# A change to a kernel

A Trainium2 kernel in raw Bass. Each change is traced through the code before it is run; then its result is given, and at the end why.

## The inputs

From the reference program:

~~~python
kernel_name = 'mk_dlrm_tower_d1_rec_r8_e8b203'
~~~

The reference program's inputs, by name, type and shape:

~~~text
dense_ctx: float32 [512, 16]
ids: int32 [512, 48]
tbl_0: float32 [1250, 32]
tbl_1: float32 [125000, 32]
tbl_2: float32 [125000, 32]
tbl_3: float32 [1000, 32]
tbl_4: float32 [125000, 32]
tbl_5: float32 [1000, 32]
tbl_6: float32 [12500, 32]
tbl_7: float32 [1000, 32]
tbl_8: float32 [1250, 32]
tbl_9: float32 [12500, 32]
tbl_10: float32 [1250, 32]
tbl_11: float32 [125000, 32]
tbl_12: float32 [1250, 32]
tbl_13: float32 [1000, 32]
tbl_14: float32 [12500, 32]
tbl_15: float32 [1000, 32]
tbl_16: float32 [1250, 32]
tbl_17: float32 [1000, 32]
tbl_18: float32 [1250, 32]
tbl_19: float32 [1250, 32]
tbl_20: float32 [1250, 32]
tbl_21: float32 [1000, 32]
tbl_22: float32 [12500, 32]
tbl_23: float32 [125000, 32]
tbl_24: float32 [1000, 32]
tbl_25: float32 [12500, 32]
tbl_26: float32 [1000, 32]
tbl_27: float32 [125000, 32]
tbl_28: float32 [1000, 32]
tbl_29: float32 [1000, 32]
tbl_30: float32 [1250, 32]
tbl_31: float32 [12500, 32]
tbl_32: float32 [12500, 32]
tbl_33: float32 [12500, 32]
tbl_34: float32 [1250, 32]
tbl_35: float32 [12500, 32]
tbl_36: float32 [12500, 32]
tbl_37: float32 [1000, 32]
tbl_38: float32 [1250, 32]
tbl_39: float32 [12500, 32]
tbl_40: float32 [1250, 32]
tbl_41: float32 [1250, 32]
tbl_42: float32 [1250, 32]
tbl_43: float32 [1000, 32]
tbl_44: float32 [1250, 32]
tbl_45: float32 [12500, 32]
tbl_46: float32 [12500, 32]
tbl_47: float32 [1250, 32]
W_top1: float32 [208, 512]
b_top1: float32 [512]
W_top2: float32 [512, 256]
b_top2: float32 [256]
W_top3: float32 [256, 1]
L0_rec_W0: float32 [2304, 128]
L0_rec_b0: float32 [128]
L0_rec_W1: float32 [3072, 128]
L0_rec_b1: float32 [128]
~~~

## The kernel

This version passes the check below.

~~~python
import numpy as np
from contextlib import ExitStack
import concourse.bass as bass
from concourse import mybir
F32 = mybir.dt.float32
F32R = mybir.dt.float32r
I32 = mybir.dt.int32
ALU = mybir.AluOpType
ACT = mybir.ActivationFunctionType
AX = mybir.AxisListType
B, F, K, C = 512, 48, 32, 128
HID = C // 2
DENSE = 16
N1, N2 = 512, 256
P = 128
NBLK = B // P
KT = 4
COLS = KT * P
TILES = B * K // COLS
U, V = 8, 16
NA = F // U
NBX, NBY = F // V, HID // V
MIX = NA
SHIFTS = U // 2 + 1
RIGHT = [("x", 1), ("x", 2), ("x", 0), ("x", "mix"), ("y", 0), ("y", 1), ("y", 2), ("y", 3)]
NG, NGX, NGY = len(RIGHT), NBX + 1, NBY
BANKS = 4
assert NGX % BANKS == 0 and NGY % BANKS == 0
PAIRS0 = [((0, 0), (0, 1)), ((0, 1), (2, 3)), ((1, 1), (0, 1)), ((1, 1), (2, 4)), ((2, 3), (0, MIX))]
PAIRS1 = [((NGX + b, NGX + b), (2 * i, 2 * i + 1)) for b in range(NBY) for i in range(NA // 2)]
PAIRS = PAIRS0 + PAIRS1
NP0, NP1, NP = len(PAIRS0), len(PAIRS1), len(PAIRS)
FIRST = [min(j for j in range(NP) if g in PAIRS[j][0]) for g in range(NG)]
LAST = [max(j for j in range(NP) if g in PAIRS[j][0]) for g in range(NG)]
KIND = "PDPNPDPNPDPNPDPNP"
assert len(KIND) == NP
SPLIT = [j for j in range(NP) if KIND[j] != "N"]
NATIVE = [j for j in range(NP) if KIND[j] == "N"]
RING = 6
SLOT = [j % RING for j in range(NP0)] + [j % RING for j in range(NP1)]
assert NP0 <= RING and NP1 % RING == 0
GATHERS_PER_STEP = 7
LOOP_FROM = 5
assert LOOP_FROM % 2 == 1 and TILES % 2 == 0
PE_TRANSPOSE = 3
PE_LEFT = {MIX: 9, 0: 10, 1: 11, 2: 13, 3: 13, 4: 15, 5: 15}
PE_RIGHT = [13, 14, 16, 16, 1, 4, 7, 10]
ACT_ROWS = 0
ACT_HIGH_X = 6
ACT_LEFT = {MIX: 10, 0: 14, 1: 14, 2: 16, 3: 16, 4: NP, 5: NP}
ACT_RELU0 = 8
ACT_RELU1 = 3
DVE_LOW_Y = 9
DVE_LOW_X = 7
DVE_SUM1 = 5
DVE_SUM0 = 1
DVE_LATE = 1
LEFT_ORDER = [MIX, 0, 1, 2, 3, 4, 5]
PICK_RIGHT = {0: NA + 1, 1: NA + 2, 2: NA + 3, 3: NA + 4, "mix": NA + 5}
NPICK = NA + 6
def pair_index(s, j):
    if isinstance(s, int):
        if s == 0:
            return j
        if s == TILES:
            return NP * s - NP1 + j - NP0
    return s * NP + (j - NP1)
def count(kinds, s, j):
    n0 = sum(1 for x in range(NP0) if KIND[x] in kinds)
    n1 = sum(1 for x in range(NP0, NP) if KIND[x] in kinds)
    here = sum(1 for x in range(j + 1) if KIND[x] in kinds)
    if isinstance(s, int):
        if s == 0:
            return here
        if s == TILES:
            here -= n0
    return s * (n0 + n1) + (here - n1)
def group_index(s, g):
    if isinstance(s, int):
        if s == 0:
            return g
        if s == TILES:
            return NG * s - NGY + g - NGX
    return s * NG + (g - NGY)
def before(s, j, here):
    at = s if isinstance(s, int) else LOOP_FROM
    x, y = at, j
    while x >= 0:
        y -= 1
        if y < 0:
            x, y = x - 1, NP - 1
        if x >= 0 and present(x, y) and here(y):
            return pair_index(s, j) - (pair_index(at, j) - pair_index(x, y) - 1)
    return None
def present(s, j):
    if isinstance(s, int):
        return 0 <= s <= TILES and not (s == 0 and j >= NP0) and not (s == TILES and j < NP0)
    return True
def steps(engine, step):
    for s in range(-1, LOOP_FROM):
        step(s, s // 2, s % 2)
    with engine.Fori(0, (TILES - 1 - LOOP_FROM) // 2) as i:
        step(i * 2 + LOOP_FROM, i + LOOP_FROM // 2, 1)
        step(i * 2 + LOOP_FROM + 1, i + LOOP_FROM // 2 + 1, 0)
    for s in (TILES - 1, TILES):
        step(s, s // 2, s % 2)
def has(s, lo, hi):
    return not isinstance(s, int) or lo <= s <= hi
def build(nc, ids, dense, tables, w0, b0, w1, b1, wt1, bt1, wt2, bt2, wt3, pick_c, mix_rows_c, factors_c, out):
    with ExitStack() as ctx:
        def sb(name, shape, dt):
            return ctx.enter_context(nc.sbuf_tensor(name, shape, dt))
        def pb(name, shape, dt):
            return ctx.enter_context(nc.psum_tensor(name, shape, dt))
        def sem(name):
            return ctx.enter_context(nc.semaphore(name))
        mix_rows = sb("mix_rows", [P, 2], I32)
        factors = sb("factors", [P, 2], F32)
        idx = sb("idx", [P, NBLK, F], I32)
        rows = sb("rows", [P, F, NBLK * K], F32)
        rows_t = sb("rows_t", [P, KT, P], F32)
        ident = sb("ident", [P, P], F32)
        pick = sb("pick", [P, NPICK, P], F32R)
        xs = sb("xs", [P, COLS], F32R)
        left = sb("left", [P, 2 * NA + 1, COLS], F32)
        y = sb("y", [P, 2, COLS], F32)
        ys = sb("ys", [P, 2, COLS], F32R)
        z = sb("z", [P, 2, COLS], F32)
        prod = sb("prod", [P, RING, 2, COLS], F32)
        prod_hi = sb("prod_hi", [P, RING, 2, COLS], F32R)
        prod_lo = sb("prod_lo", [P, RING, 2, COLS], F32R)
        w_full = sb("w_full", [P, max(1, len(NATIVE)), 2, C], F32)
        w_hi = sb("w_hi", [P, len(SPLIT), 2, C], F32R)
        w_lo = sb("w_lo", [P, len(SPLIT), 2, C], F32R)
        sums0 = sb("sums0", [P, TILES // 2, P], F32)
        sums1 = sb("sums1", [P, TILES // 2, P], F32)
        bias0 = sb("bias0", [P, 1], F32)
        bias1 = sb("bias1", [P, 1], F32)
        top1 = sb("top1", [P, 2, N1], F32)
        top2 = sb("top2", [P, N1 // P, N2], F32)
        top3 = sb("top3", [P, N2 // P], F32)
        tbias1 = sb("tbias1", [P, N1 // P], F32)
        tbias2 = sb("tbias2", [P, N2 // P], F32)
        dense_in = sb("dense_in", [P, NBLK, DENSE], F32)
        h_in = sb("h_in", [P, 2, B], F32)
        h1 = left[:, 0:N1 // P, :]
        h2 = left[:, NA:NA + N2 // P, :]
        y_out = z[0:1, 0, :]
        pick_f = sums1[:, 0:NPICK, :]
        w0_fg = prod[:, 0:3].rearrange("p r e c -> p (r e c)")[:, 0:NA * NBX * C] \
            .rearrange("p (a b c) -> p a b c", a=NA, b=NBX)
        w0_gf = prod[:, 3:6].rearrange("p r e c -> p (r e c)")[:, 0:NA * NBX * C] \
            .rearrange("p (a b c) -> p a b c", a=NA, b=NBX)
        w1_fh = left[:, 0:NA].rearrange("p a c -> p (a c)").rearrange("p (a b c) -> p a b c", a=NA, b=NBY)
        w0_mix = left[:, NA, 0:2 * C].rearrange("p (o c) -> p o c", o=2)
        def weight(j):
            found = []
            for g, a in zip(*PAIRS[j]):
                of, b = RIGHT[g]
                found.append(w0_mix[:, 0, :] if a == MIX else (w0_fg if of == "x" else w1_fh)[:, a, b, :])
            return found
        acc0 = pb("acc0", [P, COLS], F32)
        acc1 = pb("acc1", [P, COLS], F32)
        right = pb("right", [P, BANKS, COLS], F32)
        stage = pb("stage", [P, 2, COLS], F32)
        ids_in = sem("ids_in")
        gathered = [sem(f"gathered{m}") for m in range(NBLK)]
        w_in = sem("w_in")
        mix_in = sem("mix_in")
        mix_w_in = sem("mix_w_in")
        factors_in = sem("factors_in")
        pick_in = sem("pick_in")
        small_in = sem("small_in")
        dense_inn = sem("dense_inn")
        consts = sem("consts")
        picks = sem("picks")
        pad0 = sem("pad0")
        w_sum = sem("w_sum")
        w_his = sem("w_his")
        w_los = sem("w_los")
        dense_t = sem("dense_t")
        dense_c = sem("dense_c")
        zeroed = sem("zeroed")
        tile_in = sem("tile_in")
        rows_t_ready = sem("rows_t_ready")
        transposed = sem("transposed")
        x_hi = sem("x_hi")
        x_lo = sem("x_lo")
        left_made = sem("left_made")
        left_ready = sem("left_ready")
        right_ready = sem("right_ready")
        multiplied = sem("multiplied")
        hi_ready = sem("hi_ready")
        lo_by_dve = sem("lo_by_dve")
        lo_by_pool = sem("lo_by_pool")
        contracted = sem("contracted")
        y_ready = sem("y_ready")
        y_hi = sem("y_hi")
        y_lo = sem("y_lo")
        z_ready = sem("z_ready")
        summed0 = sem("summed0")
        summed1 = sem("summed1")
        h_ready = sem("h_ready")
        top_mm = sem("top_mm")
        top_act = sem("top_act")
        stored = sem("stored")
        block = ctx.enter_context(nc.Block())
        W_DMAS = U * (2 * NBX + NBY)
        def load_weight(engine, dst, src, u, b):
            engine.dma_start(dst[V * u:V * (u + 1), :, b, :], src[u, b]).then_inc(w_in, 16)
        @block.sync
        def _(sp):
            sp.dma_start(idx[:], ids.rearrange("(m p) f -> p m f", p=P)).then_inc(ids_in, 16)
            sp.dma_start(mix_rows[:], mix_rows_c).then_inc(mix_in, 16)
            sp.dma_start(factors[:], factors_c).then_inc(factors_in, 16)
            sp.dma_start(pick_f, pick_c).then_inc(pick_in, 16)
            for u in range(U):
                for b in range(NBX):
                    load_weight(sp, w0_fg, w0.rearrange("(a u b v) c -> u b v a c", a=NA, u=U, b=NBX), u, b)
                    load_weight(sp, w0_gf, w0.rearrange("(b v a u) c -> u b v a c", b=NBX, v=V, a=NA), u, b)
            sp.dma_start(bias0[:], b0.rearrange("(p o) -> p o", o=1)).then_inc(small_in, 16)
            sp.dma_start(bias1[:], b1.rearrange("(p o) -> p o", o=1)).then_inc(small_in, 16)
            sp.dma_start(tbias1[:], bt1.rearrange("(p n) -> p n", p=P)).then_inc(small_in, 16)
            sp.dma_start(tbias2[:], bt2.rearrange("(p n) -> p n", p=P)).then_inc(small_in, 16)
            sp.dma_start(top3[:], wt3.rearrange("(p n) o -> p (n o)", p=P)).then_inc(small_in, 16)
            sp.dma_start(top2[:], wt2.rearrange("(p n) c -> p n c", p=P)).then_inc(small_in, 16)
            sp.dma_start(top1[:, 1, :], wt1[HID:HID + P, :]).then_inc(small_in, 16)
            sp.dma_start(dense_in[:], dense.rearrange("(m p) d -> p m d", p=P)).then_inc(dense_inn, 16)
            sp.wait_ge(zeroed, 1)
            sp.dma_start(top1[HID:P, 0, :], wt1[0:HID, :]).then_inc(small_in, 16)
            sp.dma_start(top1[0:DENSE, 0, :], wt1[HID + P:HID + P + DENSE, :]).then_inc(small_in, 16)
            sp.wait_ge(top_act, 3)
            sp.dma_start(out.rearrange("b o -> o b"), y_out).then_inc(stored, 16)
            sp.wait_ge(stored, 16)
        @block.gpsimd
        def _(pool):
            def gather(m, f):
                nc.gpsimd.indirect_dma_start(
                    rows[:, f, m * K:(m + 1) * K], None, tables[f],
                    bass.IndirectOffsetOnAxis(ap=idx[:, m, f:f + 1], axis=0)).then_inc(gathered[m], 16)
            pool.wait_ge(ids_in, 16)
            nc.gpsimd.memset(ident[:], 0.0).then_inc(consts, 1)
            pool.wait_ge(consts, 1)
            nc.gpsimd.affine_select(out=ident[:], in_=ident[:], compare_op=ALU.not_equal, fill=1.0, base=0,
                                    pattern=[[-1, P]], channel_multiplier=1).then_inc(consts, 1)
            pool.wait_ge(mix_in, 16)
            for f in range(F):
                gather(0, f)
                if f in (8, 9):
                    nc.gpsimd.indirect_dma_start(
                        w0_mix[:, f - 8, :], None, w0,
                        bass.IndirectOffsetOnAxis(ap=mix_rows[:, f - 8:f - 7], axis=0)).then_inc(mix_w_in, 16)
            def step(s, gathers=()):
                pairs = [j for j in range(NP) if KIND[j] == "P" and present(s, j)]
                gathers = list(gathers)
                for j in pairs:
                    for m, f in gathers[:1]:
                        gather(m, f)
                    gathers = gathers[1:]
                    pool.wait_ge(hi_ready, count("DP", s, j))
                    nc.gpsimd.tensor_tensor(prod_lo[:, SLOT[j]], prod[:, SLOT[j]],
                                            prod_hi[:, SLOT[j]].bitcast(F32), ALU.subtract) \
                        .then_inc(lo_by_pool, 1)
                for m, f in gathers:
                    gather(m, f)
            def admit():
                pool.sem_inc(tile_in, 1)
            pool.wait_ge(gathered[0], 16 * F)
            for t in range(P // (KT * NBLK)):
                admit()
            tiles_per_block = TILES // NBLK
            queue = [(m, f) for m in range(1, NBLK) for f in range(F)]
            last_gather_step = (NBLK - 1) * tiles_per_block
            for s in range(last_gather_step):
                m = s // tiles_per_block + 1
                mine = [q for q in queue if q[0] == m][:GATHERS_PER_STEP]
                queue = [q for q in queue if q not in mine]
                step(s, mine)
                if s % tiles_per_block == tiles_per_block - 2:
                    pool.wait_ge(gathered[m], 16 * F)
                    for t in range(tiles_per_block):
                        admit()
            assert not queue
            with pool.Fori(last_gather_step, TILES) as s:
                step(s)
            step(TILES)
        @block.tensor
        def _(pe):
            pe.wait_ge(consts, 2)
            pe.wait_ge(dense_inn, 16)
            for m in range(NBLK):
                last = nc.tensor.transpose(acc0[0:DENSE, m * P:(m + 1) * P], dense_in[:, m, :], ident[:])
            last.then_inc(dense_t, 1)
            pe.wait_ge(picks, 1)
            pe.wait_ge(w_his, 1)
            pe.wait_ge(w_los, 1)
            pe.wait_ge(dense_c, 1)
            def transpose(t):
                pe.wait_ge(rows_t_ready, t + 1)
                if has(t, 1, TILES):
                    pe.wait_ge(left_ready, t * (NA + 1) - 1)
                for k in range(KT):
                    last = nc.tensor.transpose(stage[:, 0, k * P:(k + 1) * P], rows_t[:, k, :], ident[:])
                last.then_inc(transposed, 1)
            def make_left(t, a):
                n = LEFT_ORDER.index(a)
                if n == 0:
                    pe.wait_ge(x_hi, t + 1)
                    pe.wait_ge(x_lo, t + 1)
                if n >= 2:
                    pe.wait_ge(left_ready, t * (NA + 1) + n - 1)
                elif n == 0 and has(t, 1, TILES):
                    pe.wait_ge(left_ready, t * (NA + 1))
                nc.tensor.matmul(stage[:, (1 + n) % 2, :], pick[:, a, :], xs[:], start=True, stop=True) \
                    .then_inc(left_made, 1)
            def make_right(s, par, g):
                done = before(s, FIRST[g], lambda j: any(x != g and (x - g) % BANKS == 0 for x in PAIRS[j][0]))
                if done is not None:
                    pe.wait_ge(multiplied, done)
                if g == NGX:
                    pe.wait_ge(y_hi, s)
                    pe.wait_ge(y_lo, s)
                src = xs[:] if g < NGX else ys[:, (par + 1) % 2, :]
                nc.tensor.matmul(right[:, g % BANKS, :], pick[:, PICK_RIGHT[RIGHT[g][1]], :], src,
                                 start=True, stop=True).then_inc(right_ready, 1)
            def contract(s, j):
                layer = int(j >= NP0)
                acc = (acc0, acc1)[layer][:]
                first, final = (j == 0, j == NP0 - 1) if layer == 0 else (j == NP0, j == NP - 1)
                if j == 0 and has(s, 1, TILES):
                    pe.wait_ge(y_ready, s)
                    pe.wait_ge(y_hi, s)
                if j == NP0 and has(s, 2, TILES):
                    pe.wait_ge(z_ready, s - 1)
                slot = SLOT[j]
                if KIND[j] == "N":
                    pe.wait_ge(multiplied, pair_index(s, j) + 1)
                    n = NATIVE.index(j)
                    for e in range(2):
                        last = nc.tensor.matmul(acc, w_full[:, n, e, :], prod[:, slot, e, :],
                                                start=(first and e == 0), stop=(final and e == 1))
                else:
                    n = SPLIT.index(j)
                    pe.wait_ge(hi_ready, count("DP", s, j))
                    for e in range(2):
                        nc.tensor.matmul(acc, w_hi[:, n, e, :], prod_hi[:, slot, e, :],
                                         start=(first and e == 0), stop=False)
                        nc.tensor.matmul(acc, w_lo[:, n, e, :], prod_hi[:, slot, e, :], start=False, stop=False)
                    if KIND[j] == "D":
                        pe.wait_ge(lo_by_dve, count("D", s, j))
                    else:
                        pe.wait_ge(lo_by_pool, count("P", s, j))
                    for e in range(2):
                        last = nc.tensor.matmul(acc, w_hi[:, n, e, :], prod_lo[:, slot, e, :],
                                                start=False, stop=(final and e == 1))
                last.then_inc(contracted, 1)
            def step(s, half, par):
                for j in range(NP):
                    for ahead in (0, 1):
                        t = s + ahead
                        if not has(t, 0, TILES - 1):
                            continue
                        here = j + NP * (1 - ahead)
                        if PE_TRANSPOSE == here:
                            transpose(t)
                        for a in LEFT_ORDER:
                            if PE_LEFT[a] == here:
                                make_left(t, a)
                        for g in range(NGX):
                            if PE_RIGHT[g] == here:
                                make_right(t, (par + ahead) % 2, g)
                    for g in range(NGX, NG):
                        if PE_RIGHT[g] == j and has(s, 1, TILES):
                            make_right(s, par, g)
                    if present(s, j):
                        contract(s, j)
            steps(pe, step)
            pe.wait_ge(small_in, 16 * 9)
            pe.wait_ge(h_ready, 3)
            banks = [acc0[:], acc1[:], stage[:, 0, :], stage[:, 1, :]]
            for n in range(N1 // P):
                for c in range(2):
                    last = nc.tensor.matmul(banks[n], top1[:, c, :].rearrange("p (m n) -> p n m", m=P)[:, n, :],
                                            h_in[:, c, :], start=(c == 0), stop=(c == 1))
            last.then_inc(top_mm, 1)
            pe.wait_ge(top_act, 1)
            for n in range(N2 // P):
                for c in range(N1 // P):
                    last = nc.tensor.matmul(right[:, n, :],
                                            top2[:, c, :].rearrange("p (m n) -> p n m", m=P)[:, n, :],
                                            h1[:, c, :], start=(c == 0), stop=(c == N1 // P - 1))
            last.then_inc(top_mm, 1)
            pe.wait_ge(top_act, 2)
            for c in range(N2 // P):
                last = nc.tensor.matmul(right[0:1, 2, :], top3[:, c:c + 1], h2[:, c, :],
                                        start=(c == 0), stop=(c == N2 // P - 1))
            last.then_inc(top_mm, 1)
        @block.vector
        def _(dve):
            nc.vector.memset(rows_t[:], 0.0).then_inc(pad0, 1)
            nc.vector.memset(top1[:, 0, :], 0.0)
            nc.vector.memset(h_in[:, 0, :], 0.0).then_inc(zeroed, 1)
            dve.wait_ge(pick_in, 16)
            nc.vector.tensor_copy(pick[:], pick_f).then_inc(picks, 1)
            dve.wait_ge(zeroed, 1)
            dve.wait_ge(dense_t, 1)
            nc.vector.tensor_copy(h_in[0:DENSE, 0, :], acc0[0:DENSE, :]).then_inc(dense_c, 1)
            dve.wait_ge(w_in, 16 * W_DMAS)
            for b in range(NBX):
                nc.vector.tensor_tensor(w0_fg[:, 0:2 * b + 1, b, :], w0_fg[:, 0:2 * b + 1, b, :],
                                        w0_gf[:, 0:2 * b + 1, b, :], ALU.add).then_inc(w_sum, 1)
            dve.wait_ge(mix_w_in, 32)
            nc.vector.tensor_tensor(w0_mix[:, 0, :], w0_mix[:, 0, :], w0_mix[:, 1, :], ALU.add).then_inc(w_sum, 1)
            dve.wait_ge(factors_in, 16)
            dve.wait_ge(w_sum, NBX + 1)
            for b in range(NBX):
                nc.vector.tensor_scalar(w0_fg[:, 2 * b, b, :], w0_fg[:, 2 * b, b, :], factors[:, 0:1], None,
                                        ALU.mult).then_inc(w_sum, 1)
            nc.vector.tensor_scalar(w0_mix[:, 0, :], w0_mix[:, 0, :], factors[:, 1:2], None, ALU.mult) \
                .then_inc(w_sum, 1)
            dve.wait_ge(w_his, 1)
            for n, j in enumerate(SPLIT):
                for e, w in enumerate(weight(j)):
                    last = nc.vector.tensor_tensor(w_lo[:, n, e, :], w, w_hi[:, n, e, :].bitcast(F32),
                                                   ALU.subtract)
            last.then_inc(w_los, 1)
            def low_x(t):
                dve.wait_ge(x_hi, t + 1)
                nc.vector.tensor_tensor(xs[HID:P, :], stage[0:HID, 0, :], xs[0:HID, :].bitcast(F32),
                                        ALU.subtract).then_inc(x_lo, 1)
            def low_y(s, par):
                dve.wait_ge(y_hi, s + 1)
                dve.wait_ge(y_ready, s + 1)
                nc.vector.tensor_tensor(ys[HID:P, par, :], y[0:HID, par, :], ys[0:HID, par, :].bitcast(F32),
                                        ALU.subtract).then_inc(y_lo, 1)
            def multiply(s, par, j):
                g, a = PAIRS[j]
                if j in FIRST:
                    dve.wait_ge(right_ready, group_index(s, max(g)) + 1)
                if j < NP0:
                    dve.wait_ge(left_ready, s * (NA + 1) + max(LEFT_ORDER.index(x) for x in a) + 1)
                free = before(s, j, lambda x: SLOT[x] == SLOT[j])
                if free is not None:
                    dve.wait_ge(contracted, free)
                t_par = par if j < NP0 else 1 - par
                at = [2 * NA if x == MIX else t_par * NA + x for x in a]
                x = g[0] % BANKS
                if g[0] == g[1]:
                    r = right[:, x, :].unsqueeze(1).broadcast_to([P, 2, COLS])
                else:
                    r = right[:, x:x + 2, :]
                nc.vector.tensor_tensor(prod[:, SLOT[j]], r, left[:, at[0]:at[1] + 1:at[1] - at[0], :],
                                        ALU.mult).then_inc(multiplied, 1)
            def low(s, j):
                dve.wait_ge(hi_ready, count("DP", s, j))
                nc.vector.tensor_tensor(prod_lo[:, SLOT[j]], prod[:, SLOT[j]],
                                        prod_hi[:, SLOT[j]].bitcast(F32), ALU.subtract).then_inc(lo_by_dve, 1)
            def sum_over_k(src, dst):
                return nc.vector.tensor_reduce(dst, src.rearrange("p t (k b) -> p b (t k)", k=KT), AX.X, ALU.add)
            def sum0(s, half):
                dve.wait_ge(y_ready, s)
                sum_over_k(y[HID:P], sums0[HID:P, bass.ds(half - 1, 1), :].rearrange("p o b -> p (o b)")) \
                    .then_inc(summed0, 1)
            def sum1(s, half):
                dve.wait_ge(z_ready, s - 1)
                sum_over_k(z[:], sums1[:, bass.ds(half - 1, 1), :].rearrange("p o b -> p (o b)")) \
                    .then_inc(summed1, 1)
            def step(s, half, par):
                late = []
                for j in range(NP):
                    if present(s, j):
                        multiply(s, par, j)
                    while late and (late[0] <= j - DVE_LATE or not present(s, j)):
                        low(s, late.pop(0))
                    if present(s, j) and KIND[j] == "D":
                        late.append(j)
                    if j == DVE_SUM0 and par == 0 and has(s, 2, TILES):
                        sum0(s, half)
                    if j == DVE_SUM1 and par == 1 and has(s, 3, TILES):
                        sum1(s, half)
                    if j == DVE_LOW_Y and has(s, 0, TILES - 1):
                        low_y(s, par)
                    if j == DVE_LOW_X and has(s, -1, TILES - 2):
                        low_x(s + 1)
                while late:
                    low(s, late.pop(0))
            steps(dve, step)
            per = TILES // 2 // NBLK
            dve.wait_ge(summed0, TILES // 2)
            dve.wait_ge(dense_c, 1)
            nc.vector.tensor_reduce(h_in[HID:P, 0, :].rearrange("p (m b) -> p m b", m=NBLK),
                                    sums0[HID:P].rearrange("p (m t) b -> p m b t", t=per),
                                    AX.X, ALU.add).then_inc(h_ready, 1)
            sum1(TILES + 1, TILES // 2)
            dve.wait_ge(summed1, TILES // 2)
            nc.vector.tensor_reduce(h_in[:, 1, :].rearrange("p (m b) -> p m b", m=NBLK),
                                    sums1[:].rearrange("p (m t) b -> p m b t", t=per),
                                    AX.X, ALU.add).then_inc(h_ready, 2)
        @block.scalar
        def _(act):
            for u in range(U):
                for b in range(NBY):
                    load_weight(act, w1_fh, w1.rearrange("(a u b v) c -> u b v a c", a=NA, u=U, b=NBY), u, b)
            act.wait_ge(w_sum, 2 * (NBX + 1))
            for j in range(NP):
                for e, w in enumerate(weight(j)):
                    if j in NATIVE:
                        last = nc.scalar.copy(w_full[:, NATIVE.index(j), e, :], w)
                    else:
                        last = nc.scalar.copy(w_hi[:, SPLIT.index(j), e, :], w)
            last.then_inc(w_his, 1)
            act.wait_ge(pad0, 1)
            act.wait_ge(small_in, 16 * 9)
            act.wait_ge(w_los, 1)
            def take_rows(t):
                act.wait_ge(tile_in, t + 1)
                if has(t, 1, TILES):
                    act.wait_ge(transposed, t)
                nc.scalar.copy(rows_t[:, :, 0:F],
                               rows[:, :, bass.ds(t * KT, KT)].rearrange("p f k -> p k f")) \
                    .then_inc(rows_t_ready, 1)
            def high_x(t):
                act.wait_ge(transposed, t + 1)
                if has(t, 1, TILES):
                    act.wait_ge(right_ready, group_index(t - 1, NGX - 1) + 1)
                nc.scalar.copy(xs[0:HID, :], stage[0:HID, 0, :]).then_inc(x_hi, 1)
            def store_left(t, par, a):
                n = LEFT_ORDER.index(a)
                act.wait_ge(left_made, t * (NA + 1) + n + 1)
                if a == MIX:
                    if has(t, 1, TILES):
                        act.wait_ge(multiplied, pair_index(t - 1, NP0 - 1) + 1)
                elif has(t, 2, TILES):
                    act.wait_ge(multiplied, pair_index(t - 1, NP - NA // 2 + a // 2) + 1)
                at = 2 * NA if a == MIX else par * NA + a
                nc.scalar.copy(left[:, at, :], stage[:, (1 + n) % 2, :]).then_inc(left_ready, 1)
            def high(s, j):
                act.wait_ge(multiplied, pair_index(s, j) + 1)
                nc.scalar.copy(prod_hi[:, SLOT[j]], prod[:, SLOT[j]]).then_inc(hi_ready, 1)
            def relu0(s, half, par):
                act.wait_ge(contracted, pair_index(s, NP0 - 1) + 1)
                if has(s, 2, TILES):
                    act.wait_ge(summed0, half)
                    act.wait_ge(right_ready, group_index(s - 1, NG - 1) + 1)
                    act.wait_ge(y_lo, s - 1)
                nc.scalar.activation(ys[0:HID, par, :], acc0[0:HID, :], ACT.Relu, bias=bias0[0:HID]) \
                    .then_inc(y_hi, 1)
                nc.scalar.activation(y[:, par, :], acc0[:], ACT.Relu, bias=bias0[:]).then_inc(y_ready, 1)
            def relu1(s, half, par):
                act.wait_ge(contracted, pair_index(s - 1, NP - 1) + 1)
                if has(s, 4, TILES + 1):
                    act.wait_ge(summed1, half - 1)
                nc.scalar.activation(z[:, par, :], acc1[:], ACT.Relu, bias=bias1[:]).then_inc(z_ready, 1)
            def step(s, half, par):
                for j in range(NP):
                    if KIND[j] != "N" and present(s, j):
                        high(s, j)
                    if j == ACT_RELU1 and has(s, 2, TILES):
                        relu1(s, half, par)
                    if j == ACT_RELU0 and has(s, 0, TILES - 1):
                        relu0(s, half, par)
                    for ahead in (0, 1):
                        t = s + ahead
                        if not has(t, 0, TILES - 1):
                            continue
                        here = j + NP * (1 - ahead)
                        if ACT_ROWS == here:
                            take_rows(t)
                        if ACT_HIGH_X == here:
                            high_x(t)
                        for a in LEFT_ORDER:
                            if ACT_LEFT[a] == here:
                                store_left(t, (par + ahead) % 2, a)
            steps(act, step)
            relu1(TILES + 1, (TILES + 1) // 2, (TILES + 1) % 2)
            banks = [acc0[:], acc1[:], stage[:, 0, :], stage[:, 1, :]]
            act.wait_ge(top_mm, 1)
            for n in range(N1 // P):
                last = nc.scalar.activation(h1[:, n, :], banks[n], ACT.Relu, bias=tbias1[:, n:n + 1])
            last.then_inc(top_act, 1)
            act.wait_ge(top_mm, 2)
            for n in range(N2 // P):
                last = nc.scalar.activation(h2[:, n, :], right[:, n, :], ACT.Relu, bias=tbias2[:, n:n + 1])
            last.then_inc(top_act, 1)
            act.wait_ge(top_mm, 3)
            nc.scalar.copy(y_out, right[0:1, 2, :]).then_inc(top_act, 1)
def constants():
    picks = np.zeros((P, NPICK, P), np.float32)
    mix_rows = np.zeros((P, 2), np.int32)
    factors = np.ones((P, 2), np.float32)
    def set_pick(n, p, feature):
        picks[feature, n, p] = picks[HID + feature, n, p] = 1.0
    for p in range(P):
        for a in range(NA):
            set_pick(a, p, U * a + p // V)
        for b in range(NBY):
            set_pick(PICK_RIGHT[b], p, V * b + p % V)
        d, i, block = p // (U * NBX), p // NBX % U, p % NBX
        if d < SHIFTS:
            f, g = V * block + U + i, V * block + U + (i + d) % U
            set_pick(MIX, p, f)
            set_pick(PICK_RIGHT["mix"], p, g)
            mix_rows[p] = f * F + g, g * F + f
            factors[p, 1] = 0.5 if d in (0, U // 2) else 1.0
        factors[p, 0] = 0.5 if p % V < U else 1.0
    return picks, mix_rows, factors
def kernel(**inputs):
    import concourse.bacc as bacc
    from concourse.bass_utils import run_bass_kernel_spmd
    nc = bacc.Bacc("TRN2", target_bir_lowering=False, num_devices=1)
    arrays = {}
    def put(name, a=None):
        a = np.ascontiguousarray(inputs[name] if a is None else a)
        arrays["in_" + name] = a
        return nc.dram_tensor("in_" + name, a.shape, mybir.dt.from_np(a.dtype), kind="ExternalInput").ap()
    out = nc.dram_tensor("out_y", (B, 1), F32, kind="ExternalOutput").ap()
    tables = [put(f"tbl_{f}") for f in range(F)]
    picks, mix_rows, factors = constants()
    build(nc, put("ids"), put("dense_ctx"), tables, put("L0_rec_W0"), put("L0_rec_b0"), put("L0_rec_W1"),
          put("L0_rec_b1"), put("W_top1"), put("b_top1"), put("W_top2"), put("b_top2"), put("W_top3"),
          put("picks", picks), put("mix_rows", mix_rows), put("factors", factors), out)
    r = run_bass_kernel_spmd(nc, [arrays], core_ids=[0])
    return r.results[0]["out_y"]
~~~

## The check

Each version is built for the chip and then run in the instruction-level simulator with its race detector on. The run must end, and the outputs must be finite and agree with the reference within bounds. A version can fail by a data race, a semaphore race, a deadlock, NaN or inf, wrong values, a read of memory that it has not written, or a refusal by the build. The simulator fills memory that was never written with NaN and refuses most reads of bytes that still belong to an earlier tile.

## Change 1, to the kernel above

~~~diff
--- before.py
+++ after.py
@@ -40,14 +40,18 @@
 SLOT = [j % RING for j in range(NP0)] + [j % RING for j in range(NP1)]
 assert NP0 <= RING and NP1 % RING == 0
 GATHERS_PER_STEP = 7
+ROW_BLOCKS = 2
+TPB = TILES // NBLK
+LEFTS = 3
+SP_LOOP_FROM = 5
 LOOP_FROM = 5
-assert LOOP_FROM % 2 == 1 and TILES % 2 == 0
+assert LOOP_FROM % 2 == 1 and TILES % 2 == 0 and (TILES - SP_LOOP_FROM) % LEFTS == 0 and SP_LOOP_FROM >= LEFTS
 PE_TRANSPOSE = 3
-PE_LEFT = {MIX: 9, 0: 10, 1: 11, 2: 13, 3: 13, 4: 15, 5: 15}
+PE_MIX = 9
 PE_RIGHT = [13, 14, 16, 16, 1, 4, 7, 10]
 ACT_ROWS = 0
 ACT_HIGH_X = 6
-ACT_LEFT = {MIX: 10, 0: 14, 1: 14, 2: 16, 3: 16, 4: NP, 5: NP}
+ACT_MIX = 10
 ACT_RELU0 = 8
 ACT_RELU1 = 3
 DVE_LOW_Y = 9
@@ -55,9 +59,9 @@
 DVE_SUM1 = 5
 DVE_SUM0 = 1
 DVE_LATE = 1
-LEFT_ORDER = [MIX, 0, 1, 2, 3, 4, 5]
-PICK_RIGHT = {0: NA + 1, 1: NA + 2, 2: NA + 3, 3: NA + 4, "mix": NA + 5}
-NPICK = NA + 6
+PICK_RIGHT = {0: 0, 1: 1, 2: 2, 3: 3, "mix": 4}
+PICK_MIX = 5
+NPICK = 6
 def pair_index(s, j):
     if isinstance(s, int):
         if s == 0:
@@ -117,12 +121,14 @@
         mix_rows = sb("mix_rows", [P, 2], I32)
         factors = sb("factors", [P, 2], F32)
         idx = sb("idx", [P, NBLK, F], I32)
-        rows = sb("rows", [P, F, NBLK * K], F32)
+        rows = sb("rows", [P, F, ROW_BLOCKS * K], F32)
         rows_t = sb("rows_t", [P, KT, P], F32)
         ident = sb("ident", [P, P], F32)
         pick = sb("pick", [P, NPICK, P], F32R)
         xs = sb("xs", [P, COLS], F32R)
-        left = sb("left", [P, 2 * NA + 1, COLS], F32)
+        x_full = sb("x_full", [HID, COLS], F32)
+        left = sb("left", [P, LEFTS * NA, COLS], F32)
+        left_mix = sb("left_mix", [P, COLS], F32)
         y = sb("y", [P, 2, COLS], F32)
         ys = sb("ys", [P, 2, COLS], F32R)
         z = sb("z", [P, 2, COLS], F32)
@@ -165,6 +171,9 @@
         stage = pb("stage", [P, 2, COLS], F32)
         ids_in = sem("ids_in")
         gathered = [sem(f"gathered{m}") for m in range(NBLK)]
+        x_stored = sem("x_stored")
+        x_saved = sem("x_saved")
+        left_in = sem("left_in")
         w_in = sem("w_in")
         mix_in = sem("mix_in")
         mix_w_in = sem("mix_w_in")
@@ -186,8 +195,8 @@
         transposed = sem("transposed")
         x_hi = sem("x_hi")
         x_lo = sem("x_lo")
-        left_made = sem("left_made")
-        left_ready = sem("left_ready")
+        mix_made = sem("mix_made")
+        mix_ready = sem("mix_ready")
         right_ready = sem("right_ready")
         multiplied = sem("multiplied")
         hi_ready = sem("hi_ready")
@@ -205,9 +214,10 @@
         top_act = sem("top_act")
         stored = sem("stored")
         block = ctx.enter_context(nc.Block())
+        x_dram = nc.dram_tensor("x_dram", (LEFTS, F, COLS), F32, kind="Internal").ap()
         W_DMAS = U * (2 * NBX + NBY)
         def load_weight(engine, dst, src, u, b):
-            engine.dma_start(dst[V * u:V * (u + 1), :, b, :], src[u, b]).then_inc(w_in, 16)
+            engine.dma_start(dst[u:P:U, :, b, :], src[u, b]).then_inc(w_in, 16)
         @block.sync
         def _(sp):
             sp.dma_start(idx[:], ids.rearrange("(m p) f -> p m f", p=P)).then_inc(ids_in, 16)
@@ -229,6 +239,19 @@
             sp.wait_ge(zeroed, 1)
             sp.dma_start(top1[HID:P, 0, :], wt1[0:HID, :]).then_inc(small_in, 16)
             sp.dma_start(top1[0:DENSE, 0, :], wt1[HID + P:HID + P + DENSE, :]).then_inc(small_in, 16)
+            def save_and_copy(tile, slot):
+                sp.wait_ge(x_stored, tile(1, 1))
+                sp.dma_start(x_dram[slot], x_full[0:F, :]).then_inc(x_saved, 16)
+                sp.wait_ge(x_saved, tile(16, 16))
+                for v in range(V):
+                    sp.dma_start(left[U * v:U * (v + 1), slot * NA:(slot + 1) * NA, :],
+                                 x_dram[slot].rearrange("(a u) c -> u a c", u=U)).then_inc(left_in, 16)
+            for t in range(SP_LOOP_FROM):
+                save_and_copy(lambda a, b, t=t: a * t + b, t % LEFTS)
+            with sp.Fori(0, (TILES - SP_LOOP_FROM) // LEFTS) as i:
+                for n in range(LEFTS):
+                    save_and_copy(lambda a, b, n=n: i * (a * LEFTS) + (a * (SP_LOOP_FROM + n) + b),
+                                  (SP_LOOP_FROM + n) % LEFTS)
             sp.wait_ge(top_act, 3)
             sp.dma_start(out.rearrange("b o -> o b"), y_out).then_inc(stored, 16)
             sp.wait_ge(stored, 16)
@@ -236,7 +259,7 @@
         def _(pool):
             def gather(m, f):
                 nc.gpsimd.indirect_dma_start(
-                    rows[:, f, m * K:(m + 1) * K], None, tables[f],
+                    rows[:, f, m % ROW_BLOCKS * K:(m % ROW_BLOCKS + 1) * K], None, tables[f],
                     bass.IndirectOffsetOnAxis(ap=idx[:, m, f:f + 1], axis=0)).then_inc(gathered[m], 16)
             pool.wait_ge(ids_in, 16)
             nc.gpsimd.memset(ident[:], 0.0).then_inc(consts, 1)
@@ -266,19 +289,20 @@
             def admit():
                 pool.sem_inc(tile_in, 1)
             pool.wait_ge(gathered[0], 16 * F)
-            for t in range(P // (KT * NBLK)):
+            for t in range(TPB):
                 admit()
-            tiles_per_block = TILES // NBLK
             queue = [(m, f) for m in range(1, NBLK) for f in range(F)]
-            last_gather_step = (NBLK - 1) * tiles_per_block
+            last_gather_step = (NBLK - 1) * TPB
             for s in range(last_gather_step):
-                m = s // tiles_per_block + 1
+                m = s // TPB + 1
                 mine = [q for q in queue if q[0] == m][:GATHERS_PER_STEP]
                 queue = [q for q in queue if q not in mine]
+                if mine and mine[0][1] == 0 and m >= ROW_BLOCKS:
+                    pool.wait_ge(rows_t_ready, (m - ROW_BLOCKS + 1) * TPB)
                 step(s, mine)
-                if s % tiles_per_block == tiles_per_block - 2:
+                if s % TPB == TPB - 2:
                     pool.wait_ge(gathered[m], 16 * F)
-                    for t in range(tiles_per_block):
+                    for t in range(TPB):
                         admit()
             assert not queue
             with pool.Fori(last_gather_step, TILES) as s:
@@ -298,21 +322,19 @@
             def transpose(t):
                 pe.wait_ge(rows_t_ready, t + 1)
                 if has(t, 1, TILES):
-                    pe.wait_ge(left_ready, t * (NA + 1) - 1)
+                    pe.wait_ge(x_stored, t)
+                    pe.wait_ge(x_hi, t)
+                    pe.wait_ge(x_lo, t)
                 for k in range(KT):
                     last = nc.tensor.transpose(stage[:, 0, k * P:(k + 1) * P], rows_t[:, k, :], ident[:])
                 last.then_inc(transposed, 1)
-            def make_left(t, a):
-                n = LEFT_ORDER.index(a)
-                if n == 0:
-                    pe.wait_ge(x_hi, t + 1)
-                    pe.wait_ge(x_lo, t + 1)
-                if n >= 2:
-                    pe.wait_ge(left_ready, t * (NA + 1) + n - 1)
-                elif n == 0 and has(t, 1, TILES):
-                    pe.wait_ge(left_ready, t * (NA + 1))
-                nc.tensor.matmul(stage[:, (1 + n) % 2, :], pick[:, a, :], xs[:], start=True, stop=True) \
-                    .then_inc(left_made, 1)
+            def make_mix(t):
+                pe.wait_ge(x_hi, t + 1)
+                pe.wait_ge(x_lo, t + 1)
+                if has(t, 1, TILES):
+                    pe.wait_ge(mix_ready, t)
+                nc.tensor.matmul(stage[:, 1, :], pick[:, PICK_MIX, :], xs[:], start=True, stop=True) \
+                    .then_inc(mix_made, 1)
             def make_right(s, par, g):
                 done = before(s, FIRST[g], lambda j: any(x != g and (x - g) % BANKS == 0 for x in PAIRS[j][0]))
                 if done is not None:
@@ -363,9 +385,8 @@
                         here = j + NP * (1 - ahead)
                         if PE_TRANSPOSE == here:
                             transpose(t)
-                        for a in LEFT_ORDER:
-                            if PE_LEFT[a] == here:
-                                make_left(t, a)
+                        if PE_MIX == here:
+                            make_mix(t)
                         for g in range(NGX):
                             if PE_RIGHT[g] == here:
                                 make_right(t, (par + ahead) % 2, g)
@@ -433,24 +454,33 @@
                 dve.wait_ge(y_ready, s + 1)
                 nc.vector.tensor_tensor(ys[HID:P, par, :], y[0:HID, par, :], ys[0:HID, par, :].bitcast(F32),
                                         ALU.subtract).then_inc(y_lo, 1)
-            def multiply(s, par, j):
+            def multiply(s, lb, j):
                 g, a = PAIRS[j]
                 if j in FIRST:
                     dve.wait_ge(right_ready, group_index(s, max(g)) + 1)
-                if j < NP0:
-                    dve.wait_ge(left_ready, s * (NA + 1) + max(LEFT_ORDER.index(x) for x in a) + 1)
+                if j == 0:
+                    dve.wait_ge(left_in, 16 * V * (s + 1))
+                if MIX in a:
+                    dve.wait_ge(mix_ready, s + 1)
                 free = before(s, j, lambda x: SLOT[x] == SLOT[j])
                 if free is not None:
                     dve.wait_ge(contracted, free)
-                t_par = par if j < NP0 else 1 - par
-                at = [2 * NA if x == MIX else t_par * NA + x for x in a]
+                if MIX in a:
+                    for e in range(2):
+                        last = nc.vector.tensor_tensor(
+                            prod[:, SLOT[j], e, :], right[:, g[e] % BANKS, :],
+                            left_mix[:] if a[e] == MIX else one(left, lb[0] * NA + a[e]), ALU.mult)
+                    last.then_inc(multiplied, 1)
+                    return
                 x = g[0] % BANKS
                 if g[0] == g[1]:
                     r = right[:, x, :].unsqueeze(1).broadcast_to([P, 2, COLS])
                 else:
                     r = right[:, x:x + 2, :]
-                nc.vector.tensor_tensor(prod[:, SLOT[j]], r, left[:, at[0]:at[1] + 1:at[1] - at[0], :],
-                                        ALU.mult).then_inc(multiplied, 1)
+                two = left[:, bass.ds(lb[j >= NP0] * NA + a[0], 2, a[1] - a[0]), :]
+                nc.vector.tensor_tensor(prod[:, SLOT[j]], r, two, ALU.mult).then_inc(multiplied, 1)
+            def one(tensor, n):
+                return tensor[:, bass.ds(n, 1), :].rearrange("p o c -> p (o c)")
             def low(s, j):
                 dve.wait_ge(hi_ready, count("DP", s, j))
                 nc.vector.tensor_tensor(prod_lo[:, SLOT[j]], prod[:, SLOT[j]],
@@ -467,9 +497,10 @@
                     .then_inc(summed1, 1)
             def step(s, half, par):
                 late = []
+                lb = (s % LEFTS, (s + LEFTS - 1) % LEFTS)
                 for j in range(NP):
                     if present(s, j):
-                        multiply(s, par, j)
+                        multiply(s, lb, j)
                     while late and (late[0] <= j - DVE_LATE or not present(s, j)):
                         low(s, late.pop(0))
                     if present(s, j) and KIND[j] == "D":
@@ -517,23 +548,21 @@
                 if has(t, 1, TILES):
                     act.wait_ge(transposed, t)
                 nc.scalar.copy(rows_t[:, :, 0:F],
-                               rows[:, :, bass.ds(t * KT, KT)].rearrange("p f k -> p k f")) \
+                               rows[:, :, bass.ds(t % (ROW_BLOCKS * TPB) * KT, KT)].rearrange("p f k -> p k f")) \
                     .then_inc(rows_t_ready, 1)
             def high_x(t):
                 act.wait_ge(transposed, t + 1)
                 if has(t, 1, TILES):
                     act.wait_ge(right_ready, group_index(t - 1, NGX - 1) + 1)
                 nc.scalar.copy(xs[0:HID, :], stage[0:HID, 0, :]).then_inc(x_hi, 1)
-            def store_left(t, par, a):
-                n = LEFT_ORDER.index(a)
-                act.wait_ge(left_made, t * (NA + 1) + n + 1)
-                if a == MIX:
-                    if has(t, 1, TILES):
-                        act.wait_ge(multiplied, pair_index(t - 1, NP0 - 1) + 1)
-                elif has(t, 2, TILES):
-                    act.wait_ge(multiplied, pair_index(t - 1, NP - NA // 2 + a // 2) + 1)
-                at = 2 * NA if a == MIX else par * NA + a
-                nc.scalar.copy(left[:, at, :], stage[:, (1 + n) % 2, :]).then_inc(left_ready, 1)
+                if has(t, 1, TILES):
+                    act.wait_ge(x_saved, 16 * t)
+                nc.scalar.copy(x_full[:], stage[0:HID, 0, :]).then_inc(x_stored, 1)
+            def store_mix(t):
+                act.wait_ge(mix_made, t + 1)
+                if has(t, 1, TILES):
+                    act.wait_ge(multiplied, pair_index(t - 1, NP0 - 1) + 1)
+                nc.scalar.copy(left_mix[:], stage[:, 1, :]).then_inc(mix_ready, 1)
             def high(s, j):
                 act.wait_ge(multiplied, pair_index(s, j) + 1)
                 nc.scalar.copy(prod_hi[:, SLOT[j]], prod[:, SLOT[j]]).then_inc(hi_ready, 1)
@@ -568,9 +597,8 @@
                             take_rows(t)
                         if ACT_HIGH_X == here:
                             high_x(t)
-                        for a in LEFT_ORDER:
-                            if ACT_LEFT[a] == here:
-                                store_left(t, (par + ahead) % 2, a)
+                        if ACT_MIX == here:
+                            store_mix(t)
             steps(act, step)
             relu1(TILES + 1, (TILES + 1) // 2, (TILES + 1) % 2)
             banks = [acc0[:], acc1[:], stage[:, 0, :], stage[:, 1, :]]
@@ -591,18 +619,16 @@
     def set_pick(n, p, feature):
         picks[feature, n, p] = picks[HID + feature, n, p] = 1.0
     for p in range(P):
-        for a in range(NA):
-            set_pick(a, p, U * a + p // V)
         for b in range(NBY):
-            set_pick(PICK_RIGHT[b], p, V * b + p % V)
+            set_pick(PICK_RIGHT[b], p, V * b + p // U)
         d, i, block = p // (U * NBX), p // NBX % U, p % NBX
         if d < SHIFTS:
             f, g = V * block + U + i, V * block + U + (i + d) % U
-            set_pick(MIX, p, f)
+            set_pick(PICK_MIX, p, f)
             set_pick(PICK_RIGHT["mix"], p, g)
             mix_rows[p] = f * F + g, g * F + f
             factors[p, 1] = 0.5 if d in (0, U // 2) else 1.0
-        factors[p, 0] = 0.5 if p % V < U else 1.0
+        factors[p, 0] = 0.5 if p // U < U else 1.0
     return picks, mix_rows, factors
 def kernel(**inputs):
     import concourse.bacc as bacc
~~~

### Trace

1. The hunks, in order.
- Constants: `ROW_BLOCKS = 2`, `TPB` = 32 // 4 = 8, `LEFTS = 3`, `SP_LOOP_FROM = 5`; the left schedules shrink to `PE_MIX = 9` and `ACT_MIX = 10`; `NPICK` goes from 12 to 6.
- Buffers: `rows` is halved, `left` goes from 13 to 18 planes, `x_full` and `left_mix` are new, `x_dram` is new in DRAM.
- Semaphores: `x_stored`, `x_saved`, `left_in`, `mix_made`, `mix_ready`.
- `load_weight`: partition stride U.
- Sync: `save_and_copy` per tile.
- Pool: ring of two row blocks with a wait on `rows_t_ready`.
- PE: new waits in `transpose`; `make_mix` on `stage` bank 1.
- DVE: `multiply` indexed by `lb`; the MIX pair split in two.
- ACT: `take_rows` modulo, the `x_full` copy in `high_x`, `store_mix`.
- Constants: partition order changed from p = 16u + v to p = u + 8v.

2. Does the layout agree everywhere? The copies put feature 8a + u at partition 8v + u. `set_pick(PICK_RIGHT[b], p, V * b + p // U)` gives v = p // 8. `dst[u:P:U, :, b, :]` puts weight row (a, u, b, v) at u + 8v. `factors[p, 0]` halves v < 8. All four agree, and the mix rows keep their own order.

3. Space: `rows` -12288 bytes, `left` +10240, `left_mix` +2048, `x_full` +2048, `pick` -3072. The net is -1024 bytes per partition, so it shrinks.

4. Aliases in `left`. `w1_fh` is planes 0–5 and `w0_mix` plane 6, which are now slot 0 and the start of slot 1. The first copy into slot 0 needs `x_stored` >= 1, which ACT raises after `act.wait_ge(w_los, 1)` and after its own weight copies. Every weight reader is therefore done. At the end, `h1` and `h2` are written after `top_mm`, which follows `h_ready` and so all multiplies.

5. Row ring. Block m overwrites block m-2. For m = 2, the wait at s = 8 is `rows_t_ready` >= 8: tiles 0..7 are taken. For m = 3, at s = 16, it is 16. Tile 7 is taken in ACT's step 6, so Pool does not wait on its own future. Gathers of 7 per step finish in the seventh step (s % 8 == 6), just before the admit. The read column is t % 16 * 4: tile 15 reads 60..63, tile 16 reads 0..3, matching `m % ROW_BLOCKS * K`.

6. Can `left_in` be met by another tile's copies? The wait is `16 * V * (s + 1)` = 256(s + 1), and Sync never waits on `left_in`. Copies of tile s+1 need `x_stored` >= s+2, raised by `high_x(s + 1)` at j = 6 of ACT's step s. ACT has by then passed `high(s, 0)`, which waits for `multiplied` of pair (s, 0), itself issued after DVE's `left_in` wait. Only tile s is in flight while that wait stands. `x_saved` is waited out before each next save.

7. Reuse of a `left` slot. Tile t lands in t % 3, last used by tile t-3 up to layer 1 of step t-2. Its copy follows `high_x(t)` in step t-1, which follows `multiplied` of (t-1, 0); all of step t-2 is done. `lb` = (s % 3, (s + 2) % 3): s = 5 gives (2, 1), s = 32 gives (2, 1), and tile 31 is in slot 1. The Sync loop has 9 trips, tiles 5..31, with slots (5 + n) % 3. `x_dram[slot]` is protected by the same chain, and the read after the save by `x_saved`.

8. `left_mix`: `store_mix(t)` waits for `multiplied` of (t-1, 4), its only reader, and that reader waits for `mix_ready`. `make_mix` writes bank 1 after `mix_ready` >= t. The two MIX multiplies run on one FIFO engine, and the increment sits on the second. Slice legality: each operand is three-dimensional at most, and the slices of `left` step 1 or 2 planes.

9. Deadlock? In step t-1: transpose at PE j = 3, `high_x` at ACT j = 6, `low_x` at DVE j = 7, mix at PE j = 9, store at ACT j = 10. `transpose(t)` waits for `x_stored` >= t from the step before; ACT's `x_saved` >= 16t needs only `x_stored` >= t. No cycle appears.

10. Now `stage` bank 0. The readers of tile t are three: `nc.scalar.copy(xs[0:HID, :], stage[0:HID, 0, :]).then_inc(x_hi, 1)`, then `nc.scalar.copy(x_full[:], stage[0:HID, 0, :])` on ACT, and on DVE `low_x`, with `stage[0:HID, 0, :]` as input after `dve.wait_ge(x_hi, t + 1)`. PE's next write waits for all three. But are the second ACT copy and `low_x` ordered with each other?

11. `x_hi` fires when the first ACT copy completes, and releases DVE. ACT's next instruction waits only for `x_saved` >= 16t; for t = 0 it has no wait at all. That save of the previous tile began a whole step earlier, so it is normally met. `low_x` does not wait for `x_stored`, and the ACT copy does not wait for `x_lo`. For t = 0, in step -1, DVE has nothing to do before `low_x(0)` and sits at the wait. Both 512-column reads then start together.

12. Both touch one bank, partitions 0–63, so the same two quadrants. The Trainium skill's PSUM page states that two engines on one bank and quadrant at once raise a collision, ScalarE read against VectorE read included, and that colliding readers mostly get wrong data. Before the change, `low_x` followed the sole ACT read of that tile through `x_hi`, so the new copy creates the overlap. A detector that counts only pairs containing a write would not see it; the printed text does not settle that.

13. Weighing: layout, rings, counts and reuse close. The standing fault is the unordered pair of reads of `stage` bank 0, met first at tile 0 and again on every tile. The forecast is a PSUM bank conflict, with the remaining doubt on whether two reads are reported.

Verdict before the run: it fails with a data race (chance of passing: 42 in 100).

### Result

The version failed with a data race.

~~~text
PsumBankConflict: PSUM bank conflict (core 0): DVE READ(stage) and the earlier Activation READ(stage) both use PSUM bank 6, partitions 0-31, and nothing orders them: the earlier instruction is Activation instruction #69 and engine DVE is only synchronized with Activation instructions through #68.
Prior Instruction I-3618 : ACT TensorCopy out=[dt.float32@x_full_set:[[512, 64], [1, 512]]] in=[dt.float32@stage_set:[[1024, 64], [1, 512]]]  update:S[x_stored]++1
Current Instruction I-2823 : DVE TensorTensor wait:S[x_hi]>=1 out=[dt.float32r@xs_set+32768:[[512, 64], [1, 512]]] in=[dt.float32@stage_set:[[1024, 64], [1, 512]], dt.float32@xs_set:[[512, 64], [1, 512]]] op=AluOpType.subtract  update:S[x_lo]++1
~~~

## Trying a fix

Step 12 already found it. Activation #69 is the `x_full` copy that raises `x_stored`; DVE's `wait:S[x_hi]>=1` reaches only #68, the `xs` copy. Both reads use bank 6. `low_x` must also wait for `x_stored`, as `low_y` does for `y_ready`.

~~~diff
--- before.py
+++ after.py
@@ -448,4 +448,5 @@
             def low_x(t):
                 dve.wait_ge(x_hi, t + 1)
+                dve.wait_ge(x_stored, t + 1)
                 nc.vector.tensor_tensor(xs[HID:P, :], stage[0:HID, 0, :], xs[0:HID, :].bitcast(F32),
                                         ALU.subtract).then_inc(x_lo, 1)
~~~

The added wait puts `low_x(t)` behind both ACT reads, and `transpose` already holds the next write of the bank behind all three. The new edge closes no cycle: the `x_full` copy of tile t needs only the save of tile t - 1, which Sync issues without waiting for `x_lo`. No space or count changes. The remaining risk is a fault hidden behind the first message, perhaps in the DRAM copies or the symbolic slices; the recounted slots and semaphores show none. Chance of passing: 86 in 100.

The patched version passed the check.

The run confirms that the added wait removes the conflict and that no fault hidden behind it stops the check; the patched version was not run on a chip. It is a cure: `low_x` reads `stage` only after both ACT reads. What it gives up is the overlap of `low_x` with the `x_full` copy.

## Why change 1 failed

The deciding rule is on the Trainium skill's PSUM page: two engines on one bank and quadrant at once collide, reads against reads included. In the passing kernel the `xs` copy was ACT's only read of the transposed tile, and `x_hi` ordered it before `low_x`.

The fault would matter on a chip too: where the two reads overlap in time, the page reports the collision error and mostly wrong data.

The trace in hindsight. The forecast before the first run was right, and steps 10 to 12 decided it. Step 12 left open whether a checker reports two reads ("the printed text does not settle that"); it does, and the chance of passing was too high on that account. The net of -1024 bytes, the waits of 8 and 16 for the row ring, the slots and the 9 Sync trips all recount, and the patched version passed with them unchanged.

To carry over. When a change adds an access to a PSUM bank, check that something orders it against every other engine's access to the same bank and quadrant. Two reads that overlap in time collide too, and an increment on an earlier instruction does not cover the new access.
